# A change to a kernel

A Trainium2 kernel in raw Bass. Each change is traced through the code before it is run; then its result is given, and at the end why.

## The inputs

From the reference program:

~~~python
kernel_name = 'mk_seq_preln_d1_jaxref_r2_728c2d'
_drawn_inputs = setup_inputs
def setup_inputs(seed: int=0):
    np.random.seed(seed)
    _w = jnp.asarray
    def _L0_attn_setup():
        import jax, jax.numpy as jnp
        import numpy as np
        FP32_EPS = 1.1920929e-07
        def rms_norm(x):
            return x * jax.lax.rsqrt(jnp.mean(x * x, axis=-1, keepdims=True) + FP32_EPS)
        key = jax.random.key(seed)
        k1, k2, k3, k4 = jax.random.split(key, 4)
        n_embd, n_qkv = (512, 512)
        B, T = (4, 4096)
        def casted_init(k, out_f, in_f):
            s = 3.0 ** 0.5 * in_f ** (-0.5)
            return jax.random.uniform(k, (out_f, in_f), jnp.float32, -s, s)
        return {'x': jax.random.normal(k1, (B, T, n_embd), jnp.float32), 'w_qkv': casted_init(k2, 3 * n_qkv, n_embd), 'w_swiglu': casted_init(k3, 2 * n_embd, n_qkv), 'w_out': casted_init(k4, n_embd, n_embd)}
    _L0_attn_in = _L0_attn_setup()
    def _L0_ffn_setup():
        import jax, jax.numpy as jnp
        import numpy as np
        E = 8
        K = 2
        B, S, H = (4, 1024, 512)
        key = jax.random.key(seed)
        k1, k2, k3 = jax.random.split(key, 3)
        hidden_states = jax.random.normal(k1, (B, S, H), dtype=jnp.float32)
        weight = jax.random.normal(k2, (E, H, H), dtype=jnp.float32) * 0.02
        bias = jnp.zeros((E, H), dtype=jnp.float32)
        router_weight = jax.random.normal(k3, (E, H), dtype=jnp.float32) * 0.01
        router_bias = jnp.zeros((E,), dtype=jnp.float32)
        return {'hidden_states': hidden_states, 'weight': weight, 'bias': bias, 'router_weight': router_weight, 'router_bias': router_bias}
    _L0_ffn_in = _L0_ffn_setup()
    _d = {'L0_attn_x': _L0_attn_in['x'], 'L0_attn_w_qkv': _L0_attn_in['w_qkv'], 'L0_attn_w_swiglu': _L0_attn_in['w_swiglu'], 'L0_attn_w_out': _L0_attn_in['w_out'], 'L0_ffn_weight': _L0_ffn_in['weight'], 'L0_ffn_bias': _L0_ffn_in['bias'], 'L0_ffn_router_weight': _L0_ffn_in['router_weight'], 'L0_ffn_router_bias': _L0_ffn_in['router_bias']}
    _x0 = _d['L0_attn_x']
    _d['L0_attn_x'] = jax.random.normal(jax.random.fold_in(jax.random.key(seed), 1), (8, 1024, 512), dtype=_x0.dtype)
    del _x0
    return _d
def setup_inputs(seed=0):
    import zlib
    import numpy as np
    out = dict(_drawn_inputs(seed))
    spreads = {'L0_ffn_bias': (0.0, 0.1), 'L0_ffn_router_bias': (0.0, 0.1)}
    factors = {'L0_attn_w_qkv': 2.906}
    for name, (base, spread) in spreads.items():
        noise = np.random.default_rng([zlib.crc32(name.encode()), seed]).standard_normal(out[name].shape)
        drawn = base * np.exp(spread * noise) if base else spread * noise
        out[name] = jnp.asarray(drawn.astype(out[name].dtype))
    for name, factor in factors.items():
        out[name] = (out[name] * factor).astype(out[name].dtype)
    return out
~~~

## The kernel

This version passes the check below. Parts that the changes do not touch are left out, as marked.

~~~python
import numpy as np
import concourse.bass as bass
from concourse import mybir
from contextlib import ExitStack
T = 64
H = 512
E = 8
NP = E * (E - 1) // 2
PAIRS = [(a, b) for a in range(E) for b in range(a + 1, E)]
FIRST = [0] + [sum(E - 1 - c for c in range(a + 1)) for a in range(E - 1)]
BLK = 8
EARLY = 16
LATE = T + NP - 1 - EARLY
STRIDE = 10240
ROW = 528
LN_EPS = 1e-05
RMS_EPS = 1.1920929e-07
Q1 = 1.0 + RMS_EPS
Q0 = LN_EPS * RMS_EPS
MAGIC = 12582912.0
HALF = 0.5 - 1.0 / 256.0
NSR = 8
def build_program(nc, x, wq, wk, wv, wu, wg, wo, wm, bm, wr, br, consts, out):
    f32, f32r = mybir.dt.float32, mybir.dt.float32r
    bf16, u32, i32 = mybir.dt.bfloat16, mybir.dt.uint32, mybir.dt.int32
    ALU = mybir.AluOpType
    ACT = mybir.ActivationFunctionType
    AX = mybir.AxisListType
    NB = T // BLK
    NJ = EARLY + LATE
    Z = T - 1
    EB = NB - 2
# ... lines 33 to 39 left out
    x1d = nc.dram_tensor("x1_scratch", [T * 128, ROW], f32).ap()
    x1v = x1d.rearrange("(t p) h -> t p h", p=128)
# ... lines 42 to 47 stand in the diff
            return ctx.enter_context(nc.sbuf_tensor(name, shape, dt))
        def sem(name):
            return ctx.enter_context(nc.semaphore(name))
        R = sb("R", [128, E * 4096], f32r)
        F = sb("F", [128, 8 * 512], f32r)
        B = sb("B", [128, 28 * 512 + 32])
        def blk(n, m=1):
            at = n * 512 + (32 if n >= 18 else 0)
            return B[:, at:at + m * 512]
        Rf, Ff = R[:, :].bitcast(f32), F[:, :].bitcast(f32)
        X = [blk(0), blk(1), blk(2)]
# ... lines 59 to 69 left out
        at0 = 20 * 512 + 32
        XG = [B[:, at0 + n * ROW:at0 + (n + 1) * ROW] for n in range(NXG)]
# ... lines 72 to 78 stand in the diff
            return F[:, n * 512:(n + 1) * 512], Ff[:, n * 512:(n + 1) * 512]
        def w3(slot, part, k, lo=0, n=512):
            at = slot * 4096 + part * 2048 + k * 512 + lo
            return R[:, at:at + n]
        ident = sb("ident", [128, 128])
        one = sb("one", [128, 1])
        ones = one[:, 0:1].broadcast_to([128, 128])
# ... lines 86 to 97 left out
        qrow = sb("qrow", [128, NP])
        qnum = sb("qnum", [128, NP])
        jcol = sb("jcol", [128, 1])
# ... lines 101 to 116 left out
        L = sb("L", [128, E, 2 * BLK])
        pot = sb("pot", [128, T], u32)
        rtmp = sb("rtmp", [128, 4 * E * BLK])
        m12 = sb("m12", [128, E * BLK], bf16)
        PM = sb("PM", [128, NP * BLK], bf16)
# ... lines 122 to 128 stand in the diff
        TA = [pG, pU]
        YB = [pK, pV, pQ]
        s = {n: sem("s_" + n) for n in (
# ... lines 132 to 138 stand in the diff
        dix0 = sem("d_ix0")
        dx1st = [sem(f"d_x1st{n}") for n in range(2)]
        dua = sem("d_ua")
        dub = [sem(f"d_ub{n}") for n in range(2)]
        dust = [sem(f"d_ust{n}") for n in range(4)]
# ... lines 144 to 150 stand in the diff
        def nth(i, ring):
            return 16 * (i // ring + 1)
        home = [ST[0], ST[1], blk(16, 4), blk(8, 4), ST[0], ST[1]]
        def HS(u):
            at = 6 * 4096 + (u % 4) * 1024
            return R[:, at:at + 512], R[:, at + 512:at + 1024]
# ... lines 157 to 163 stand in the diff
                    e.wait_ge(s["xs"], i - 2)
                    e.wait_ge(s["xx"], i - 2)
                e.dma_start(X[i % 3], xd[i]).then_inc(dx[i % 3], 16)
# ... lines 167 to 175 left out
            def pair_bias_load():
                e.wait_ge(s["wlo"], 6)
                for a in range(E - 1):
                    n = E - 1 - a
                    e.dma_start(SU[0][FIRST[a]:FIRST[a] + n, :],
                                bm[a:a + 1, :].broadcast_to([n, H])).then_inc(dpbl, 16)
                    e.dma_start(SU[1][FIRST[a]:FIRST[a] + n, :], bm[a + 1:E, :]).then_inc(dpbl, 16)
            def pair_bias_store():
                e.wait_ge(s["pb"], 1)
                e.dma_start(pbd, SU[0][0:NP, :]).then_inc(dpbs, 16)
# ... lines 186 to 194 left out
            def unit_store(u):
                a, b, k = UNITS[u]
                e.wait_ge(s["ul"], u + 1)
# ... lines 198 to 239 stand in the diff
            load_w(0)
            load_w(1)
            load_x(1)
            e.wait_ge(s["setup"], 5)
            for n in range(5):
                e.dma_start(ixd.rearrange("(n p j) o -> n p (j o)", n=5, p=128)[n], zt).then_inc(dix0, 16)
# ... lines 246 to 254 left out
            for i in range(T):
# ... lines 256 to 263 left out
                if i == 3:
                    pair_bias_store()
# ... lines 266 to 273 stand in the diff
            store(Z - 1)
            for t in range(3, 7):
                load_pair(t)
            store(Z)
            load_pair(7)
            for t in range(8, NJ):
# ... lines 280 to 286 stand in the diff
            def pool_x(i):
                r = i % NSR
# ... lines 289 to 291 left out
                p.tensor_scalar(r1[:, r:r + 1], pr[:, r, 0:1], 1.0, None, ALU.add).then_inc(s["r1"], 1)
                if i:
                    p.wait_ge(s["XT"], i)
                p.tensor_scalar(XS, X[i % 3], nm[:, r:r + 1], pr[:, r, 1:2], ALU.add, ALU.mult).then_inc(s["xs"], 1)
# ... lines 296 to 298 left out
                p.tensor_scalar(XX[i % 4], X[i % 3], nm[:, r:r + 1], r1[:, r:r + 1],
                                ALU.add, ALU.mult).then_inc(s["xx"], 1)
            def rms(i, j):
                r = i % NSR
                p.wait_ge(s[f"sq{j}"], i + 1)
                p.tensor_scalar(sa[:, r, j:j + 1], ss[:, r, j:j + 1], 1.0 / H, RMS_EPS,
                                ALU.mult, ALU.add).then_inc(s[f"ra{j}"], 1)
# ... lines 306 to 312 left out
            def yl(i):
# ... lines 314 to 316 left out
                p.tensor_tensor(fr(3)[0], DD, fr(2)[1], ALU.subtract).then_inc(s["yl"], 1)
# ... lines 318 to 327 left out
            def pair_bias():
                p.wait_ge(dpbl, 16 * 2 * (E - 1))
                p.tensor_tensor(SU[0][0:NP, :], SU[0][0:NP, :], SU[1][0:NP, :], ALU.add).then_inc(s["pb"], 1)
            def unit_add(u):
# ... lines 332 to 334 left out
                p.wait_ge(dub[u % 2], nth(u, 2))
# ... lines 336 to 339 left out
                p.tensor_tensor(SU[u % 2], UA[:, k * 512:(k + 1) * 512], UB[u % 2], ALU.add).then_inc(s["ua"], 1)
            def unit_lo(u):
                hi, lo = HS(u)
                p.wait_ge(s["uh"], u + 1)
                p.tensor_tensor(lo, SU[u % 2], hi.bitcast(f32), ALU.subtract).then_inc(s["ul"], 1)
            def place(t):
                if t % BLK == 0:
                    p.wait_ge(s["rt"], placed[t // BLK])
                if t == 0:
                    p.wait_ge(dix0, 80)
# ... lines 350 to 365 stand in the diff
                p.indirect_dma_start(XG[J % NXG], None, x1d[0:have, :], bass.IndirectOffsetOnAxis(ap=idx[:, J:J + 1], axis=0),
                                     bounds_check=have - 1, oob_is_err=False).then_inc(dg[J % NXG], 16)
            def scatter(J):
                p.wait_ge(s["ya"], J + 1)
                p.indirect_dma_start(od, bass.IndirectOffsetOnAxis(ap=idx[:, J:J + 1], axis=0), YO[J % 3], None,
# ... lines 371 to 374 left out
            sent = 0
            for i in range(T):
# ... lines 377 to 390 left out
                for b in range(EB + 1):
                    if i > RM_I[b]:
                        for _ in range(4):
                            if sent < BLK * (b + 1):
                                place(sent)
                                sent += 1
            yl(Z)
            x2n(Z - 1)
# ... lines 399 to 407 stand in the diff
                    for _ in range(2):
# ... lines 409 to 414 stand in the diff
        def scalar_program(a):
# ... lines 416 to 418 left out
            def unit_hi(u):
                hi, lo = HS(u)
                a.wait_ge(s["ua"], u + 1)
                if u >= 4:
                    a.wait_ge(dust[u % 4], nth(u - 4, 4))
                a.activation(hi, SU[u % 2], ACT.Copy).then_inc(s["uh"], 1)
            def xh(i):
                a.wait_ge(s["XT"], i + 1)
                if i:
                    a.wait_ge(s["Qm"], i)
                a.activation(fr(0)[0], pX[:, :], ACT.Copy).then_inc(s["xh"], 1)
            def sq(i, j):
                r = i % NSR
                a.wait_ge(s["Km" if j == 0 else "Qm"], i + 1)
# ... lines 433 to 557 left out
        def vector_program(v):
# ... lines 559 to 579 left out
            def kv(i):
# ... lines 581 to 584 left out
                v.tensor_tensor(KVT, WT, pV[:, :], ALU.mult).then_inc(s["kv"], 1)
# ... lines 586 to 621 left out
            def hl(i):
                v.wait_ge(s["hh"], i + 1)
                v.tensor_tensor(fr(5)[0], pH[:, :], fr(4)[1], ALU.subtract).then_inc(s["hl"], 1)
            def x1(i):
                r = i % NSR
                v.wait_ge(s["Om"], i + 1)
                v.wait_ge(s["xx"], i + 1)
                if i >= 2:
                    v.wait_ge(dx1st[i % 2], nth(i - 2, 2))
                v.scalar_tensor_tensor(out=X1[i % 2], in0=XX[i % 4], scalar=nm[:, r:r + 1], in1=pO[:, :],
                                       op0=ALU.subtract, op1=ALU.add).then_inc(s["x1"], 1)
# ... lines 633 to 638 left out
                v.tensor_scalar(a2[:, r:r + 1], mv2[:, r, 1:2], LN_EPS, None, ALU.add).then_inc(s["ln"], 1)
            def x2l(i):
                v.wait_ge(s["x2t"], i + 1)
                v.tensor_tensor(fr(7)[0], pH[:, :], fr(6)[1], ALU.subtract).then_inc(s["x2l"], 1)
            def lg(i):
                v.wait_ge(s["LTT"], i + 1)
                if i + 4 in RM_I:
# ... lines 646 to 651 stand in the diff
                v.wait_ge(s["gh"], J + 1)
                v.tensor_tensor(fr(2 * (J % 2) + 1)[0], TA[J % 2][:, :], fr(2 * (J % 2))[1],
                                ALU.subtract).then_inc(s["gl"], 1)
            def xb(J):
                if J == 0:
# ... lines 657 to 663 stand in the diff
                v.tensor_tensor(x1_, x1_, B[:, bass.ds(at, 512)], ALU.add).then_inc(s["xb"], 1)
            def ya(J):
                v.wait_ge(s["MM"], J + 1)
                v.wait_ge(s["xb"], J + 1)
                if J >= 3:
                    v.wait_ge(dout[J % 3], nth(J - 3, 3))
                else:
                    v.wait_ge(s[("den", "y", "HT")[J]], T)
                v.tensor_tensor(YO[J % 3], YB[J % 3][:, :], XG[J % NXG][:, 0:512], ALU.add).then_inc(s["ya"], 1)
            done = [0]
            def ready():
                if done[0]:
                    v.wait_ge(s["rt"], done[0])
                done[0] += 1
            def route(b):
# ... lines 679 to 696 left out
                    v.tensor_reduce(mx, Ls.rearrange("p e t -> p t e"), AX.X, ALU.max).then_inc(s["rt"], 1)
# ... lines 698 to 703 left out
                    v.tensor_tensor(en(t1), en(t1), revb, ALU.mult).then_inc(s["rt"], 1)
                    yield
                    ready()
                    v.tensor_reduce(k1, en(t1).rearrange("p e t -> p t e"), AX.X, ALU.max).then_inc(s["rt"], 1)
# ... lines 708 to 713 left out
                v.tensor_tensor(m12[:, :], M1, t1, ALU.add).then_inc(s["rt"], 1)
                yield
                P3, M3 = en(PM[:, :]), en(m12[:, :])
                for c in range(E - 1):
                    ready()
                    w = E - 1 - c
                    v.tensor_tensor(P3[:, FIRST[c]:FIRST[c] + w, :], M3[:, c:c + 1, :].broadcast_to([128, w, n]),
                                    M3[:, c + 1:E, :], ALU.mult).then_inc(s["rt"], 1)
                    yield
                ready()
                v.tensor_tensor_scan(INC[:, :], seg[:, :], PM[:, :], 0.0, ALU.mult, ALU.add).then_inc(s["rt"], 1)
                yield "ranks"
                ready()
                v.wait_ge(s["RM"], b + 1)
                at = rtmp[:, 0:NP * n]
                v.tensor_tensor(at, pX[:, 288:288 + NP * n], PM[:, :], ALU.mult).then_inc(s["rt"], 1)
                yield
                if b >= EB:
                    ready()
                    v.tensor_copy(cnt[:, :], pX[:, 160:160 + NP]).then_inc(s["rt"], 1)
                    yield
                ready()
                v.tensor_tensor(CAR[:, :], CAR[:, :], en(INC[:, :])[:, :, n - 1], ALU.add).then_inc(s["rt"], 1)
                yield
                row = rtmp[:, NP * n:NP * n + n]
                ready()
                v.tensor_reduce(row, en(at).rearrange("p q t -> p t q"), AX.X, ALU.add).then_inc(s["rt"], 1)
                yield
                ready()
# ... lines 743 to 751 stand in the diff
                v.tensor_scalar(f, cnt[:, :], 1.0 / 128, (127.0 / 128 if late else 0.0) - HALF,
                                ALU.mult, ALU.add).then_inc(s["rt"], 1)
                yield
                ready()
                v.tensor_scalar(f, f, MAGIC, MAGIC, ALU.add, ALU.subtract).then_inc(s["rt"], 1)
# ... lines 757 to 763 stand in the diff
                    yield
                    ready()
                    v.tensor_scalar(col, col, -1.0, float(LATE), ALU.mult, ALU.add).then_inc(s["rt"], 1)
                    yield
                    ready()
                    v.tensor_scalar(c, qnum[:, :], col, None, ALU.is_lt).then_inc(s["rt"], 1)
                    yield
# ... lines 771 to 802 stand in the diff
                ready()
                v.tensor_scalar(gb, beg, jcol[:, 0:1], None, ALU.is_le).then_inc(s["rt"], 1)
                yield
                ready()
# ... lines 807 to 875 stand in the diff
                yield from table(1)
            def early_block():
                yield from route(EB)
# ... lines 879 to 882 left out
            v.memset(one[:, :], 1.0).then_inc(s["setup"], 1)
# ... lines 884 to 893 left out
            routing = [iter(())]
# ... lines 895 to 901 stand in the diff
                    if i == BLK * b + BLK - 1 + 5:
                        routing[0] = early_block() if b == EB else route(b)
                m = 2 if i >= BLK * EB + BLK - 1 + 5 else 1
# ... lines 905 to 929 left out
                if i >= 4:
                    lg(i - 4)
                    if i in RM_I:
                        held[0] = False
# ... lines 934 to 940 stand in the diff
                    side(m)
                if i == 0:
                    split_lo(3)
                if i == 1:
                    v.wait_ge(s["wrh"], 1)
                    v.tensor_tensor(wrr[:, :, E:2 * E], wrs[:, :, :], wrf[:, :, 0:E],
                                    ALU.subtract).then_inc(s["wrl"], 1)
# ... lines 948 to 950 left out
            x2l(Z - 2)
# ... lines 952 to 958 stand in the diff
            x2l(Z - 1)
            x1(Z)
            for J in range(NJ):
# ... lines 962 to 964 left out
                if 1 < J + 1 < NJ:
                    gl(J + 1)
                if J == 2:
# ... lines 968 to 979 stand in the diff
                    ins = pe.transpose(dst[:, k * 128:(k + 1) * 128], src[:, k * 128:(k + 1) * 128], ident[:, :])
                return ins
            def token_mm(bank, slot, hi, lo):
# ... lines 983 to 988 left out
            def pe_x(i):
# ... lines 990 to 998 left out
                transposes(pX, XS).then_inc(s["XT"], 1)
# ... lines 1000 to 1034 left out
            def om(i):
# ... lines 1036 to 1040 left out
                token_mm(pO, 5, fr(4)[0], fr(5)[0]).then_inc(s["Om"], 1)
            def pe_r(i):
# ... lines 1043 to 1046 left out
                transposes(pH, X2[i % 2]).then_inc(s["XR"], 1)
            def pe_lg(i):
# ... lines 1049 to 1053 left out
                pe.wait_ge(s["xl"], min(i + 4, Z) + 1)
                if i + 3 in RM_I:
# ... lines 1056 to 1061 stand in the diff
                                    start=(n == 0), stop=(n == 7))
                ins.then_inc(s["LG"], 1)
            def pe_lt(i):
                pe.wait_ge(s["lt"], i + 1)
                pe.wait_ge(s["xl"], min(i + 5, Z) + 1)
                pe.transpose(pX[:, 256:256 + 2 * E], LT[:, :], ident[0:2 * E, 0:2 * E]).then_inc(s["LTT"], 1)
            def ranks(b):
# ... lines 1069 to 1077 left out
                pe.matmul(rk, trib[:, :], PM[:, :], start=True, stop=False)
                pe.matmul(rk, oneb[:, :], CAR[:, :].unsqueeze(2).broadcast_to([128, NP, n]), start=False, stop=False)
                pe.matmul(rk, oneb[:, :], q80[:, :].unsqueeze(2).broadcast_to([128, NP, n]), start=False, stop=False)
                pe.matmul(rk, oneb[:, :], INC[:, :], start=False, stop=True).then_inc(s["RM"], 1)
# ... lines 1082 to 1089 stand in the diff
                    pe.wait_ge(s["gl"], J - 1)
                else:
                    pe.wait_ge(s["h"], T)
                transposes(TA[J % 2], XN[J % 2]).then_inc(s["GT"], 1)
            def mm(J):
                if J == 0:
# ... lines 1096 to 1102 stand in the diff
                if J < 3:
                    pe.wait_ge(s[("scw", "sckv", "den")[J]], T)
# ... lines 1105 to 1113 left out
                ins.then_inc(s["MM"], 1)
# ... lines 1115 to 1141 left out
            pe_lt(Z - 3)
            gm(Z)
# ... lines 1144 to 1149 stand in the diff
            om(Z)
            pe_r(Z - 1)
            pe_lg(Z - 1)
            for J in range(NJ):
# ... lines 1154 to 1162 left out
                    pe_lt(Z)
                if J == RM_J:
# ... lines 1165 to 1176 stand in the diff
            sync_program(e)
# ... lines 1178 to 1189 left out
def kernel(**inputs):
# ... lines 1191 to 1194 left out
    def give(name, a):
        a = np.ascontiguousarray(a)
        arrays[name] = a
        aps[name] = nc.dram_tensor(name, a.shape, mybir.dt.from_np(a.dtype), kind="ExternalInput").ap()
        return aps[name]
# ... lines 1200 to 1206 left out
    consts = {
        "ident": give("c_ident", np.eye(128, dtype=np.float32)),
        "tri": give("c_tri", ((ar[:, None] < ar[None, :]).astype(np.float32) - 1).astype(bf)),
        "oneb": give("c_one", np.ones((128, 128), bf)),
        "rev": give("c_rev", np.tile(np.arange(E, 0, -1, dtype=np.float32), (128, 1))),
# ... lines 1212 to 1218 stand in the diff
    x = give("in_x", inputs["L0_attn_x"])
    wq, wk, wv = [give(f"in_w{n}", wqkv[i * H:(i + 1) * H].T) for i, n in enumerate("qkv")]
    wu, wg = [give(f"in_w{n}", wsw[i * H:(i + 1) * H].T) for i, n in enumerate("ug")]
    wo = give("in_wo", np.asarray(inputs["L0_attn_w_out"]).T)
# ... lines 1223 to 1230 left out
~~~

## The check

Each version is built for the chip and then run in the instruction-level simulator with its race detector on. The run must end, and the outputs must be finite and agree with the reference within bounds. A version can fail by a data race, a semaphore race, a deadlock, NaN or inf, wrong values, a read of memory that it has not written, or a refusal by the build. The simulator fills memory that was never written with NaN and refuses most reads of bytes that still belong to an earlier tile.

## Change 1, to the kernel above

~~~diff
--- before.py
+++ after.py
@@ -42,6 +42,7 @@
     pwd = nc.dram_tensor("pair_weights", [NP, 128, 4096], f32).ap()
     pbd = nc.dram_tensor("pair_biases", [NP, H], f32).ap()
     ixd = nc.dram_tensor("token_scratch", [NP * STRIDE, 1], i32).ap()
+    ixr = ixd.rearrange("(r c) o -> r (c o)", c=128)
     ctx = ExitStack()
     with ctx:
         def sb(name, shape, dt=f32):
@@ -72,7 +73,10 @@
         at0 += NXG * ROW
         idx = B[:, at0:at0 + NJ].bitcast(u32)
         at0 = 27 * 512 + 32
-        tw, tb, tp, tr_, tf = [B[0:1, at0 + n * NJ:at0 + (n + 1) * NJ].bitcast(i32) for n in range(5)]
+        tc, tw = [B[0:1, at0 + n * NJ:at0 + (n + 1) * NJ].bitcast(i32) for n in range(2)]
+        at0 += 2 * NJ
+        idi = B[0:LATE, at0:at0 + 128].bitcast(i32)
+        idf = B[0:LATE, at0 + 128:at0 + 256]
         XN = [blk(26), TH_]
         YO = [CW, CKV, S1]
         def fr(n):
@@ -122,7 +126,9 @@
         INC = sb("INC", [128, NP * BLK], bf16)
         CAR = sb("CAR", [128, NP], bf16)
         cnt = sb("cnt", [128, NP])
-        tkn = sb("tkn", [128, NP + 1])
+        tkn, runq, newq = [sb(n, [128, NP]) for n in ("tkn", "runq", "newq")]
+        early = sb("early", [128, 2 + NP])
+        rowi = sb("rowi", [128, 1], u32)
         pK, pV, pQ, pG, pU, pO, pX, pH = [
             ctx.enter_context(nc.psum_tensor(n, [128, 512], f32))
             for n in ["pK", "pV", "pQ", "pG", "pU", "pO", "pX", "pH"]]
@@ -132,7 +138,7 @@
             "setup stat bns xl kv scw sckv den rec y s1 h hl x1 bn2 ln x2l lg rt wlo wrl gl xb ya "
             "whi xh sq0 sq1 expk expq yh th hh x2t lt wrh gh xn uh "
             "pr r1 xs xx ra0 rr0 ra1 rr1 nq yl pr2 x2n ua ul pb "
-            "XT Km Vm Qm TW TKV TQ Gm Um HT Om XR LG LTT RM TT GT MM").split()}
+            "XT Km Vm Qm TW TKV TQ Gm Um HT Om XR LG LTT RM TT IT GT MM").split()}
         dx = [sem(f"d_x{n}") for n in range(3)]
         dw = [sem(f"d_w{n}") for n in range(6)]
         dconst = [sem(f"d_const{n}") for n in range(2)]
@@ -144,7 +150,7 @@
         dpbl = sem("d_pbl")
         dpbs = sem("d_pbs")
         dscat = [sem(f"d_scat{n}") for n in range(2)]
-        did = [sem(f"d_id{n}") for n in range(8)]
+        did = [sem(f"d_id{n}") for n in range(2)]
         dwb = [sem(f"d_wb{n}") for n in range(8)]
         dg = [sem(f"d_g{n}") for n in range(NXG)]
         dout = [sem(f"d_out{n}") for n in range(3)]
@@ -157,7 +163,7 @@
         def units(i):
             return [u for u in (2 * (i - U0), 2 * (i - U0) + 1) if 0 <= u < NU]
         RM_I = [BLK * b + BLK - 1 + 7 for b in range(NB - 2)] + [BLK * EB + BLK - 1 + 6]
-        TT_I, RM_J, TT_J = Z, 5, 9
+        TT_I, RM_J, TT_J, IT_J = Z, 5, 9, 11
         def sync_program(e):
             def load_x(i):
                 if i >= 3:
@@ -198,42 +204,25 @@
                 at = 6 * 4096 + (u % 4) * 1024
                 e.dma_start(pwd[u // 4].rearrange("p (s k n) -> p s k n", s=2, k=4)[:, :, k, :],
                             Rf[:, at:at + 1024].rearrange("p (s n) -> p s n", s=2)).then_inc(dust[u % 4], 16)
-            def load_ids(t):
-                if t == 0:
-                    e.wait_ge(dscat[0], 16 * BLK * (EB + 1))
-                if t == EARLY:
-                    e.wait_ge(dscat[1], 16 * (T - BLK * (EB + 1)))
-                row = e.value_load(tr_[0:1, t:t + 1], min_val=0, max_val=NP * STRIDE - 128)
-                e.dma_start(idx[:, t:t + 1].bitcast(i32), ixd[bass.ds(row, 128), :]).then_inc(did[t % 8], 16)
             def load_pair(t):
                 if t == 0:
                     for u in range(NU - 4, NU):
                         e.wait_ge(dust[u % 4], nth(u, 4))
                     e.wait_ge(dpbs, 16)
-                    e.wait_ge(s["xx"], T)
                 if 2 <= t < 8:
                     e.wait_ge(s[("Km", "Vm", "Qm", "Gm", "Um", "Om")[t - 2]], T)
-                if t == 3:
-                    e.wait_ge(s["XT"], T)
-                if t == 4:
-                    e.wait_ge(s["kv"], T)
-                    e.wait_ge(s["TW"], T)
-                if t == 5:
-                    e.wait_ge(s["TKV"], T)
-                if t == 6:
-                    e.wait_ge(s["TQ"], T)
-                if t == 7:
-                    e.wait_ge(s["yl"], T)
                 if t >= 8:
                     e.wait_ge(s["MM"], t - 7)
                     e.wait_ge(s["xb"], t - 7)
-                pair = e.value_load(tp[0:1, t:t + 1], min_val=0, max_val=NP - 1)
-                new = e.value_load(tf[0:1, t:t + 1], min_val=0, max_val=1)
-                at = e.value_load(tb[0:1, t:t + 1], min_val=0, max_val=7 * 512)
-                e.dma_start(B[:, bass.ds(at, 512)], pbd[bass.ds(pair, 1), :].broadcast_to([128, H]),
-                            cond=new).then_inc(dwb[t % 8], 16)
-                to = e.value_load(tw[0:1, t:t + 1], min_val=0, max_val=7 * 4096)
-                e.dma_start(Rf[:, bass.ds(to, 4096)], pwd[bass.ds(pair, 1), :, :].rearrange("o p n -> p (o n)"),
+                code = e.value_load(tc[0:1, t:t + 1], min_val=0, max_val=NP * 16 - 1)
+                slot, new, pair = code % 8, (code // 8) % 2, code // 16
+                e.dma_start(Rf[:, bass.ds(slot * 4096, 4096)],
+                            pwd[bass.ds(pair, 1), :, :].rearrange("o p n -> p (o n)"),
+                            cond=new, max_dma_last_dim=2048).then_inc(dwb[t % 8], 16)
+                if t < 8:
+                    for name in (("TQ",), ("yl",), ("xx",), (), (), ("XT",), ("kv", "TW"), ("TKV",))[t]:
+                        e.wait_ge(s[name], T)
+                e.dma_start(B[:, bass.ds(slot * 512, 512)], pbd[bass.ds(pair, 1), :].broadcast_to([128, H]),
                             cond=new).then_inc(dwb[t % 8], 16)
             load_x(0)
             e.dma_start(ident[:, :], consts["ident"]).then_inc(dconst[0], 16)
@@ -266,8 +255,6 @@
                 for u in units(i + 1):
                     unit_load(u)
             e.wait_ge(s["rt"], tab_done[0])
-            for t in range(8):
-                load_ids(t)
             load_pair(0)
             load_pair(1)
             load_pair(2)
@@ -280,7 +267,6 @@
                 if t == EARLY:
                     e.wait_ge(s["rt"], tab_done[1])
                 load_pair(t)
-                load_ids(t)
             for t in range(NJ - 3, NJ):
                 e.wait_ge(dout[t % 3], nth(t, 3))
         def pool_program(p):
@@ -350,16 +336,24 @@
                     p.wait_ge(dconst[1], 176)
                 p.indirect_dma_start(ixd, bass.IndirectOffsetOnAxis(ap=pot[:, t:t + 1], axis=0),
                                      tok[:, t:t + 1], None).then_inc(dscat[t // (BLK * (EB + 1))], 16)
+            def read_ids(late):
+                lo, nj = (BLK * (EB + 1), LATE) if late else (0, EARLY)
+                hi = T if late else BLK * (EB + 1)
+                p.wait_ge(dscat[late], 16 * (hi - lo))
+                p.wait_ge(s["rt"], rows_made[late])
+                p.indirect_dma_start(idi[0:nj, :], None, ixr,
+                                     bass.IndirectOffsetOnAxis(ap=rowi[0:nj, 0:1], axis=0)).then_inc(did[late], 16)
             def gather(J):
                 if J == 0:
+                    p.wait_ge(s["rt"], ids_made[0])
                     for t in (BLK * (EB + 1) - 2, BLK * (EB + 1) - 1):
                         p.wait_ge(dx1st[t % 2], nth(t, 2))
                     p.wait_ge(s["ua"], NU)
                     p.wait_ge(s["ul"], NU)
                 if J == EARLY:
+                    p.wait_ge(s["rt"], ids_made[1])
                     for t in (T - 2, T - 1):
                         p.wait_ge(dx1st[t % 2], nth(t, 2))
-                p.wait_ge(did[J % 8], nth(J, 8))
                 if J >= NXG:
                     p.wait_ge(s["ya"], J - NXG + 1)
                 have = T * 128 if J >= EARLY else 128 * BLK * (EB + 1)
@@ -399,9 +393,11 @@
             while sent < BLK * (EB + 1):
                 place(sent)
                 sent += 1
+            read_ids(0)
             for J in range(NXG - 1):
                 gather(J)
             x2n(Z)
+            asked = NJ
             for J in range(1, NJ):
                 scatter(J - 1)
                 if J > RM_J:
@@ -409,6 +405,10 @@
                         if sent < T:
                             place(sent)
                             sent += 1
+                            if sent == T:
+                                asked = J
+                if J == asked + 1:
+                    read_ids(1)
                 if J + NXG - 2 < NJ:
                     gather(J + NXG - 2)
             scatter(NJ - 1)
@@ -646,6 +646,8 @@
                     v.wait_ge(s["RM"], RM_I.index(i + 4) + 1)
                 if i + 4 == TT_I:
                     v.wait_ge(s["TT"], 1)
+                if i == Z - 2:
+                    v.wait_ge(s["IT"], 1)
                 v.tensor_reduce(L[:, :, i % (2 * BLK)], pX[:, 256:256 + 2 * E].rearrange("p (s e) -> p e s", e=E),
                                 AX.X, ALU.add).then_inc(s["lg"], 1)
             def gl(J):
@@ -657,7 +659,7 @@
                     v.wait_ge(s["rt"], tab_done[0])
                 if J == EARLY:
                     v.wait_ge(s["rt"], tab_done[1])
-                at = v.value_load(tb[0:1, J:J + 1], min_val=0, max_val=7 * 512)
+                at = v.value_load(tw[0:1, J:J + 1], min_val=0, max_val=7) * 512
                 v.wait_ge(dwb[J % 8], 2 * nth(J, 8))
                 v.wait_ge(s["xn"], J + 1)
                 x1_ = XG[J % NXG][:, 0:512]
@@ -743,9 +745,15 @@
                 v.tensor_copy(pot[:, b * n:(b + 1) * n], row).then_inc(s["rt"], 1)
                 yield
             def table(late):
-                c, f, end, beg, ro, ge, gb = [rtmp[:, k * 32:k * 32 + NP] for k in range(7)]
-                col, pc, rc = [rtmp[:, 224 + k:225 + k] for k in range(3)]
+                f, end, beg, c, ge, gb, hold = [rtmp[:, k * 32:k * 32 + NP] for k in range(7)]
+                col, sl, fl = [rtmp[:, 224 + k:225 + k] for k in range(3)]
+                c3 = rtmp[:, 228:231]
+                q4 = PM[:, 0:6 * NP].bitcast(f32).rearrange("p (a q) -> p a q", a=3)
+                o4 = INC[:, 0:6 * NP].bitcast(f32).rearrange("p (a q) -> p a q", a=3)
+                ise, cume = early[:, 2:2 + NP], hold
+                nrun, big = early[:, 0:1], early[:, 1:2]
                 j0, nj = (EARLY, LATE) if late else (0, EARLY)
+                now = slice(j0, j0 + nj)
                 if not late:
                     v.wait_ge(s["ul"], NU)
                 ready()
@@ -757,7 +765,10 @@
                 yield
                 if late:
                     ready()
-                    v.tensor_tensor(f, f, tkn[:, 0:NP], ALU.subtract).then_inc(s["rt"], 1)
+                    v.tensor_tensor(f, f, tkn[:, :], ALU.subtract).then_inc(s["rt"], 1)
+                    yield
+                    ready()
+                    v.tensor_scalar(f, f, 1.0, None, ALU.max).then_inc(s["rt"], 1)
                     yield
                     ready()
                     v.tensor_reduce(col, f, AX.X, ALU.add).then_inc(s["rt"], 1)
@@ -771,32 +782,73 @@
                     ready()
                     v.tensor_tensor(f, f, c, ALU.add).then_inc(s["rt"], 1)
                     yield
-                ready()
-                v.tensor_tensor_scan(end, ones[:, 0:NP], f, 0.0, ALU.mult, ALU.add).then_inc(s["rt"], 1)
-                yield
+                    ready()
+                    v.tensor_tensor(ge, f, ise, ALU.mult).then_inc(s["rt"], 1)
+                    yield
+                    ready()
+                    v.tensor_tensor(gb, f, ge, ALU.subtract).then_inc(s["rt"], 1)
+                    yield
+                    ready()
+                    v.tensor_tensor_scan(c, ones[:, 0:NP], ge, 0.0, ALU.mult, ALU.add).then_inc(s["rt"], 1)
+                    yield
+                    ready()
+                    v.tensor_tensor_scan(end, ones[:, 0:NP], gb, c[:, NP - 1:NP], ALU.mult, ALU.add).then_inc(s["rt"], 1)
+                    yield
+                    ready()
+                    v.tensor_tensor(c, c, end, ALU.subtract).then_inc(s["rt"], 1)
+                    yield
+                    ready()
+                    v.tensor_tensor(c, c, ise, ALU.mult).then_inc(s["rt"], 1)
+                    yield
+                    ready()
+                    v.tensor_tensor(end, end, c, ALU.add).then_inc(s["rt"], 1)
+                    yield
+                else:
+                    ready()
+                    v.tensor_tensor_scan(end, ones[:, 0:NP], f, 0.0, ALU.mult, ALU.add).then_inc(s["rt"], 1)
+                    yield
                 ready()
                 v.tensor_tensor(beg, end, f, ALU.subtract).then_inc(s["rt"], 1)
                 yield
                 if late:
                     ready()
-                    v.tensor_tensor(c, tkn[:, 0:NP], beg, ALU.subtract).then_inc(s["rt"], 1)
-                    yield
-                    ready()
-                    v.scalar_tensor_tensor(out=ro, in0=c, scalar=128.0, in1=qrow[:, :],
-                                           op0=ALU.mult, op1=ALU.add).then_inc(s["rt"], 1)
+                    v.tensor_tensor(c, tkn[:, :], beg, ALU.subtract).then_inc(s["rt"], 1)
+                    yield
+                    ready()
+                    v.tensor_tensor(q4[:, 0, :], c, qrow[:, :], ALU.add).then_inc(s["rt"], 1)
                     yield
                 else:
                     ready()
                     v.tensor_scalar(c, beg, -1.0, float(EARLY), ALU.mult, ALU.add).then_inc(s["rt"], 1)
                     yield
                     ready()
-                    v.scalar_tensor_tensor(out=tkn[:, 0:NP], in0=c, scalar=0.0, in1=f,
+                    v.scalar_tensor_tensor(out=tkn[:, :], in0=c, scalar=0.0, in1=f,
                                            op0=ALU.max, op1=ALU.min).then_inc(s["rt"], 1)
                     yield
                     ready()
-                    v.scalar_tensor_tensor(out=ro, in0=beg, scalar=-128.0, in1=qrow[:, :],
-                                           op0=ALU.mult, op1=ALU.add).then_inc(s["rt"], 1)
-                    yield
+                    v.tensor_scalar(ise, tkn[:, :], 0.0, None, ALU.is_gt).then_inc(s["rt"], 1)
+                    yield
+                    ready()
+                    v.tensor_tensor_scan(cume, ones[:, 0:NP], ise, 0.0, ALU.mult, ALU.add).then_inc(s["rt"], 1)
+                    yield
+                    ready()
+                    v.tensor_copy(nrun, cume[:, NP - 1:NP]).then_inc(s["rt"], 1)
+                    yield
+                    ready()
+                    v.tensor_scalar(runq[:, :], cume, 5.0, None, ALU.add).then_inc(s["rt"], 1)
+                    yield
+                    ready()
+                    v.tensor_copy(newq[:, :], ise).then_inc(s["rt"], 1)
+                    yield
+                    ready()
+                    v.tensor_tensor(q4[:, 0, :], qrow[:, :], beg, ALU.subtract).then_inc(s["rt"], 1)
+                    yield
+                ready()
+                v.tensor_copy(q4[:, 1, :], qnum[:, :]).then_inc(s["rt"], 1)
+                yield
+                ready()
+                v.tensor_copy(q4[:, 2, :], runq[:, :]).then_inc(s["rt"], 1)
+                yield
                 ready()
                 v.tensor_scalar(ge, end, jcol[:, 0:1], None, ALU.is_le).then_inc(s["rt"], 1)
                 yield
@@ -807,69 +859,84 @@
                 v.tensor_tensor(gb, gb, ge, ALU.subtract).then_inc(s["rt"], 1)
                 yield
                 ready()
-                v.tensor_reduce(pc, ge, AX.X, ALU.add).then_inc(s["rt"], 1)
-                yield
-                ready()
-                v.tensor_tensor(gb, gb, ro, ALU.mult).then_inc(s["rt"], 1)
-                yield
-                ready()
-                v.tensor_reduce(col, gb, AX.X, ALU.add).then_inc(s["rt"], 1)
-                yield
-                ready()
-                v.scalar_tensor_tensor(out=rc, in0=jcol[:, 0:1], scalar=128.0, in1=col,
+                v.tensor_tensor(o4, q4, gb.unsqueeze(1).broadcast_to([128, 3, NP]), ALU.mult).then_inc(s["rt"], 1)
+                yield
+                ready()
+                v.tensor_reduce(c3, o4, AX.X, ALU.add).then_inc(s["rt"], 1)
+                yield
+                ready()
+                v.tensor_tensor(rowi[:, :], c3[:, 0:1], jcol[:, :], ALU.add).then_inc(s["rt"], 1)
+                yield
+                ready()
+                v.scalar_tensor_tensor(out=ge, in0=beg, scalar=jcol[:, 0:1], in1=newq[:, :],
+                                       op0=ALU.is_equal, op1=ALU.mult).then_inc(s["rt"], 1)
+                yield
+                ready()
+                v.tensor_reduce(fl, ge, AX.X, ALU.add).then_inc(s["rt"], 1)
+                yield
+                ready()
+                v.tensor_scalar(sl, c3[:, 2:3], 0.125, 1.0 / 16 - 0.5, ALU.mult, ALU.add).then_inc(s["rt"], 1)
+                yield
+                ready()
+                v.tensor_scalar(sl, sl, MAGIC, MAGIC, ALU.add, ALU.subtract).then_inc(s["rt"], 1)
+                yield
+                ready()
+                v.scalar_tensor_tensor(out=sl, in0=sl, scalar=-8.0, in1=c3[:, 2:3],
+                                       op0=ALU.mult, op1=ALU.add).then_inc(s["rt"], 1)
+                yield
+                ready()
+                v.scalar_tensor_tensor(out=col, in0=c3[:, 1:2], scalar=16.0, in1=sl,
+                                       op0=ALU.mult, op1=ALU.add).then_inc(s["rt"], 1)
+                yield
+                ready()
+                v.scalar_tensor_tensor(out=col, in0=fl, scalar=8.0, in1=col,
                                        op0=ALU.mult, op1=ALU.add).then_inc(s["rt"], 1)
                 yield "rows"
-                prow, run = PM[0:1, 0:2 * nj].bitcast(f32), INC[0:1, 0:2 * nj].bitcast(f32)
-                fr_, b8 = rtmp[0:1, 0:nj], rtmp[0:1, 80:80 + nj]
-                now = slice(j0, j0 + nj)
                 ready()
                 v.wait_ge(s["TT"], 1 + late)
-                v.tensor_copy(prow, pX[0:1, 288:288 + nj]).then_inc(s["rt"], 1)
-                yield
-                ready()
-                v.tensor_copy(tr_[:, now], pX[0:1, 384:384 + nj]).then_inc(s["rt"], 1)
-                yield
-                ready()
-                v.tensor_copy(tp[:, now], prow).then_inc(s["rt"], 1)
-                yield
-                ready()
-                v.tensor_tensor(run[:, 1:nj], prow[:, 1:nj], prow[:, 0:nj - 1], ALU.not_equal).then_inc(s["rt"], 1)
-                yield
-                ready()
-                v.memset(run[:, 0:1], 1.0).then_inc(s["rt"], 1)
-                yield
-                ready()
-                v.tensor_copy(tf[:, now], run).then_inc(s["rt"], 1)
-                yield
-                ready()
-                v.tensor_tensor_scan(fr_, one[0:1, 0:1].broadcast_to([1, nj]), run,
-                                     tkn[0:1, NP:NP + 1] if late else -1.0, ALU.mult, ALU.add).then_inc(s["rt"], 1)
+                v.tensor_copy(tc[:, now], pX[0:1, 288:288 + nj]).then_inc(s["rt"], 1)
+                yield
+                ready()
+                v.tensor_copy(tw[:, now], pX[0:1, 384:384 + nj]).then_inc(s["rt"], 1)
                 yield
                 if not late:
                     ready()
-                    v.tensor_copy(tkn[0:1, NP:NP + 1], fr_[:, nj - 1:nj]).then_inc(s["rt"], 1)
-                    yield
-                ready()
-                v.tensor_scalar(b8, fr_, 0.125, 1.0 / 16 - 0.5, ALU.mult, ALU.add).then_inc(s["rt"], 1)
-                yield
-                ready()
-                v.tensor_scalar(b8, b8, MAGIC, MAGIC, ALU.add, ALU.subtract).then_inc(s["rt"], 1)
-                yield
-                ready()
-                v.scalar_tensor_tensor(out=b8, in0=b8, scalar=-8.0, in1=fr_,
-                                       op0=ALU.mult, op1=ALU.add).then_inc(s["rt"], 1)
-                yield
-                ready()
-                v.tensor_scalar(tb[:, now], b8, 512.0, None, ALU.mult).then_inc(s["rt"], 1)
-                yield
-                ready()
-                v.tensor_scalar(run, b8, 2.0, -8.0, ALU.is_ge, ALU.mult).then_inc(s["rt"], 1)
-                yield
-                ready()
-                v.tensor_tensor(b8, b8, run, ALU.add).then_inc(s["rt"], 1)
-                yield
-                ready()
-                v.tensor_scalar(tw[:, now], b8, 6.0, 4096.0, ALU.add, ALU.mult).then_inc(s["rt"], 1)
+                    v.tensor_scalar(big, nrun, 8.5, None, ALU.is_ge).then_inc(s["rt"], 1)
+                    yield
+                    ready()
+                    v.tensor_scalar(c, qnum[:, :], 1.0, nrun, ALU.add, ALU.add).then_inc(s["rt"], 1)
+                    yield
+                    ready()
+                    v.tensor_tensor(c, c, cume, ALU.subtract).then_inc(s["rt"], 1)
+                    yield
+                    ready()
+                    v.tensor_tensor(ge, cume, c, ALU.subtract).then_inc(s["rt"], 1)
+                    yield
+                    ready()
+                    v.tensor_tensor(ge, ge, ise, ALU.mult).then_inc(s["rt"], 1)
+                    yield
+                    ready()
+                    v.tensor_tensor(c, c, ge, ALU.add).then_inc(s["rt"], 1)
+                    yield
+                    ready()
+                    v.tensor_tensor(col, nrun, big, ALU.mult).then_inc(s["rt"], 1)
+                    yield
+                    ready()
+                    v.tensor_scalar(runq[:, :], c, col, 5.0, ALU.add, ALU.add).then_inc(s["rt"], 1)
+                    yield
+                    ready()
+                    v.tensor_scalar(c, ise, -1.0, 1.0, ALU.mult, ALU.add).then_inc(s["rt"], 1)
+                    yield
+                    ready()
+                    v.tensor_scalar(newq[:, :], c, big, None, ALU.max).then_inc(s["rt"], 1)
+                    yield
+                ready()
+                v.wait_ge(did[late], 16)
+                v.tensor_copy(idf[0:nj, :], idi[0:nj, :]).then_inc(s["rt"], 1)
+                yield "ids"
+                ready()
+                v.wait_ge(s["IT"], 1 + late)
+                v.tensor_copy(idx[:, now], pX[:, 288:288 + nj]).then_inc(s["rt"], 1)
                 yield
             def last_block():
                 yield from route(NB - 1)
@@ -895,7 +962,7 @@
             held = [False]
             def side(m=1):
                 for _ in range(m):
-                    if not held[0] and next(routing[0], None) in ("ranks", "rows"):
+                    if not held[0] and next(routing[0], None) in ("ranks", "rows", "ids"):
                         held[0] = True
             for i in range(T):
                 for b in range(EB + 1):
@@ -934,7 +1001,7 @@
                         side(6)
                     if i == TT_I:
                         held[0] = False
-                        side(15)
+                        side(2)
                     side(m)
                 if i:
                     hc(i - 1)
@@ -952,7 +1019,10 @@
             lg(Z - 3)
             x1(Z - 1)
             hc(Z)
+            side(11)
             lg(Z - 2)
+            held[0] = False
+            side(1)
             hl(Z)
             gl(0)
             gl(1)
@@ -968,12 +1038,12 @@
                     lg(Z)
                     routing[0] = last_block()
                     held[0] = False
-                if J in (RM_J + 1, TT_J + 1):
+                if J in (RM_J + 1, TT_J + 1, IT_J + 1):
                     held[0] = False
                 side(8)
                 xb(J)
                 ya(J)
-            assert done[0] == tab_done[1], (done[0], tab_done)
+            assert done[0] == ids_made[1], (done[0], ids_made)
         def tensor_program(pe):
             def transposes(dst, src):
                 for k in range(4):
@@ -1056,6 +1126,8 @@
                     pe.wait_ge(s["rt"], ranks_read[RM_I.index(i + 3)])
                 if i + 3 == TT_I:
                     pe.wait_ge(s["rt"], rows_made[0] + 2)
+                if i == Z - 1:
+                    pe.wait_ge(s["rt"], ids_made[0])
                 for n in range(8):
                     ins = pe.matmul(pX[0:2 * E, 0:128], wrr[:, n % 4, :],
                                     fr(6 + n // 4)[0][:, n % 4 * 128:(n % 4 + 1) * 128],
@@ -1082,8 +1154,12 @@
             def rows(late):
                 nj = LATE if late else EARLY
                 pe.wait_ge(s["rt"], rows_made[late])
-                pe.transpose(pX[0:1, 288:288 + nj], rtmp[0:nj, 225:226], ident[0:nj, 0:nj])
-                pe.transpose(pX[0:1, 384:384 + nj], rtmp[0:nj, 226:227], ident[0:nj, 0:nj]).then_inc(s["TT"], 1)
+                pe.transpose(pX[0:1, 288:288 + nj], rtmp[0:nj, 224:225], ident[0:nj, 0:nj])
+                pe.transpose(pX[0:1, 384:384 + nj], rtmp[0:nj, 225:226], ident[0:nj, 0:nj]).then_inc(s["TT"], 1)
+            def ids(late):
+                nj = LATE if late else EARLY
+                pe.wait_ge(s["rt"], ids_made[late] - 1)
+                pe.transpose(pX[:, 288:288 + nj], idf[0:nj, :], ident[0:nj, 0:nj]).then_inc(s["IT"], 1)
             def gt(J):
                 pe.wait_ge(s["xn"], J + 1)
                 if J >= 2:
@@ -1096,7 +1172,7 @@
                     pe.wait_ge(s["rt"], tab_done[0])
                 if J == EARLY:
                     pe.wait_ge(s["rt"], tab_done[1])
-                at = pe.value_load(tw[0:1, J:J + 1], min_val=0, max_val=7 * 4096)
+                at = pe.value_load(tw[0:1, J:J + 1], min_val=0, max_val=7) * 4096
                 hi, lo = fr(2 * (J % 2))[0], fr(2 * (J % 2) + 1)[0]
                 bank = YB[J % 3]
                 pe.wait_ge(dwb[J % 8], 2 * nth(J, 8))
@@ -1144,6 +1220,7 @@
             pe_lg(Z - 2)
             um(Z)
             pe_lt(Z - 2)
+            ids(0)
             pe_h(Z)
             gt(0)
             gt(1)
@@ -1165,12 +1242,15 @@
                     ranks(NB - 1)
                 if J == TT_J:
                     rows(1)
-        base = [24 * b for b in range(NB - 1)] + [24 * (NB - 2) + 25 + 29]
+                if J == IT_J:
+                    ids(1)
+        base = [24 * b for b in range(NB - 1)] + [24 * (NB - 2) + 25 + 40]
         marks_made = [n + 20 for n in base]
         ranks_read = [n + (22 if b >= EB else 21) for b, n in enumerate(base)]
         placed = [n + (25 if b >= EB else 24) for b, n in enumerate(base)]
-        rows_made = [placed[EB] + 14, placed[NB - 1] + 18]
-        tab_done = [placed[EB] + 29, placed[NB - 1] + 32]
+        rows_made = [placed[EB] + 26, placed[NB - 1] + 33]
+        tab_done = [rows_made[0] + 2, rows_made[1] + 2]
+        ids_made = [placed[EB] + 40, placed[NB - 1] + 37]
         block = ctx.enter_context(nc.Block())
         @block.sync
         def _(e):
@@ -1212,7 +1292,7 @@
         "seg": give("c_seg", seg.reshape(128, NP * BLK).astype(bf)),
         "tok": give("c_tok", (ar[:, None] + 128 * np.arange(T)[None, :]).astype(np.int32)),
         "q80": give("c_q80", np.tile(STRIDE // 128 * q, (128, 1)).astype(bf)),
-        "qrow": give("c_qrow", np.tile(STRIDE * q, (128, 1))),
+        "qrow": give("c_qrow", np.tile(STRIDE // 128 * q, (128, 1))),
         "qnum": give("c_qnum", np.tile(q, (128, 1))),
         "jcol": give("c_jcol", ar[:, None].astype(np.float32)),
     }
~~~

### Trace

1. The hunks, in order:
 - `ixr`: view of `ixd` as rows of 128.
 - Block 27 of B: five index rows become `tc, tw`, plus `idi`, `idf` on partitions 0 to 74.
 - New SBUF: `runq`, `newq`, `early`, `rowi`. `tkn` shrinks to NP columns.
 - New semaphore `IT`. `did` shrinks from 8 to 2. New constant `IT_J = 11`.
 - Sync: `load_ids` is gone, and `load_pair` decodes `code` and splits its waits between the weight and bias DMAs.
 - Pool: `read_ids(late)` gathers token rows, and `gather` waits `ids_made`.
 - Vector: `lg` waits `IT` at Z-2, `xb` scales `tw`, `table` is rewritten, and the `side` counts change.
 - Tensor: `pe_lg` waits `ids_made[0]`, `rows` moves its columns, `ids` is added, and `mm` scales `tw`.
 - Constants: `base`, `rows_made`, `tab_done`, `ids_made`, and `qrow` in units of 128.

2. Sizes. NP = 28, LATE = 64 + 28 - 1 - 16 = 75, NJ = 91. Block 27 starts at 13856. `tc, tw` take 182 columns, then `idi` 128 and `idf` 128, in all 438 of 512. `q4` and `o4` take 6*28 = 168 bf16 of the 224 in PM and INC, which is 84 fp32 = 3*28. In `rtmp`, `hold` ends at column 220, `col, sl, fl` sit at 224 to 226, `c3` at 228 to 230, of 256. Everything fits and nothing overlaps.

3. The code word. `col` = 16*pair + 8*new + slot, at most 27*16 + 15 = 447, the bound `NP * 16 - 1`. The slot comes from `run/8 + 1/16 - 0.5` rounded by MAGIC: run 5 gives 0.1875, rounded 0, slot 5; run 8 gives 0.5625, rounded 1, slot 0. The first run is 1 + 5 = 6, so the early slots go 6, 7, 0, 1, 2, 3, 4, 5.

4. Do the moved bias waits still match the slots? Slot 6 is guarded by `TQ`, 7 by `yl`, 0 by `xx`, 3 by `XT`, 4 by `kv` and `TW`, 5 by `TKV`. The old table had slots 0, 1, 2 first, with `xx` at t = 0 and `XT` at t = 3 for slot 3, `kv`/`TW` for 4, `TKV` for 5, `TQ` for 6, `yl` for 7. The assignment is the same after rotation. Weight slots were 6, 7, 0, ... before (`tw` = b8 + 6, less 8 if b8 is at least 2), so their waits stand in place.

5. Semaphore `rt` is counted by position, so the operations per table must equal the constants. First the old code, to test the method. Early, up to `yield "rows"`: f, magic, end, beg, c, tkn, ro, ge, gb, gb-ge, pc, gb*ro, col, rc = 14, which is `placed[EB] + 14`. After it: prow, tr_, tp, run, memset, tf, fr_, tkn, three b8, tb, run, b8, tw = 15, giving 29. Both match. Old late: 14 less the three early ones (c, tkn, ro), plus sub, reduce, col, is_lt, add, c, ro = 18, which also matches.

6. New late table up to `"rows"`:
 - f, magic: 2.
 - `f - tkn`, max with 1, reduce, col, is_lt, add: 8.
 - ge, gb, scan c, scan end, c - end, c*ise, end + c: 15.
 - beg: 16. c and `q4[:, 0, :]`: 18. `q4` rows 1 and 2: 20.
 - ge, gb, gb - ge: 23.
 - o4, c3, rowi, ge, fl, sl, sl, sl, col, col: 33.
 `rows_made[1] = placed[NB-1] + 33` matches. Then tc, tw, idf, idx make 37, matching `ids_made[1]`.

7. New early table up to `"rows"`:
 - f, magic: 2. Scan end: 3. beg: 4.
 - The else branch: c (5), tkn (6), ise (7), cume (8), nrun (9), runq (10), newq (11), `q4[:, 0, :]` (12).
 - `q4[:, 1, :]` and `q4[:, 2, :]`: 14.
 - ge, gb, gb - ge: 17.
 - The same ten as in step 6: 27.
 The constant says `rows_made = [placed[EB] + 26, ...]`. The disagreement is one.

8. Is one of those operations without a `ready()` or an increment? Each line of the branch, from `v.tensor_scalar(ise, ...)` through `v.tensor_copy(nrun, ...)`, `runq`, `newq` and `q4[:, 0, :]`, has its own `ready()` and `.then_inc(s["rt"], 1)`. The shared part is 2 + 1 + 2 + 3 + 10 = 18. Late adds 15 for 33, agreeing with its constant. Early adds 1 + 8 = 9 for 27. The shared part is thus confirmed by the late constant, and the excess lies in the early branch.

9. After the early `"rows"`: tc, tw; then big, c, c - cume, ge, ge*ise, c + ge, col, runq, c, newq = 10; then idf, idx. That is 14, so the early table makes 27 + 14 = 41. `ids_made[0]` is `placed[EB] + 40`, and `base` also adds 40 for the last block.

10. What the builder then meets. `ready` adds one to `done[0]` per operation. With `placed[EB]` = 144 + 25 = 169, the early table ends at 210, route(NB-1) at 235, and the late table at 272. The constants give base[7] = 209, placed[7] = 234, `ids_made[1]` = 271. The line `assert done[0] == ids_made[1], (done[0], ids_made)` compares 272 with 271 and raises while the vector program is being built.

11. Could the early generator be dropped one step short, so that the totals agree? At i = Z, `held[0] = False` and `side(2)` emit tc and tw, then `side(m)` twice with m = 2, then `side(11)`: 17 steps for the 13 up to `"ids"`. The hold is then cleared, and `side(1)` emits the idx copy before `routing[0] = last_block()`. All 41 are emitted if `"rows"` is reached before TT_I. The other `side` calls of iterations 60 to 63 are partly left out, so that arrival is not fully printed. A late arrival would leave the schedule broken as well, since `lg` waits `TT` and `IT` at fixed places.

12. What the constant would do without the assert. `rows(0)` waits 26, before `fl` is folded into `col` by operation 27. Unless another wait covers operation 27, the PE would transpose `col` while VectorE rewrites it, a race on `rtmp`. `ids(0)` waits `ids_made[0] - 1` = 39 operations, before the idf copy, which is the 40th. These come only after a successful build.

13. Remaining places. `read_ids` gathers `idi` with `rowi`, written before `"rows"`, after all of that half's `dscat` increments. The late rewrite of `rowi` comes after the early `did[0]` wait on VectorE. `nrun` and `col` are [128, 1] fp32 scalar operands, which VectorE may take. PM and INC are reused only after `s["RM"]` has been waited for in `route`. None of these gives an earlier failure.

14. Weighing. The early operation count is 27 against a constant of 26, and it carries through to the final assertion as 272 against 271. That happens on every build, before any simulation, so the race of step 12 is not reached. The forecast is a stop at build time by the kernel's own count check. The left-out `side` calls are the main uncertainty.

Verdict before the run: the build refuses it (chance of passing: 4 in 100).

### Result

The version failed with a data race.

~~~text
PsumBankConflict: PSUM bank conflict (core 0): PE WRITE(pX) and the earlier DVE READ(pX) both use PSUM bank 6, partitions 0-31, and nothing orders them: the earlier instruction is DVE instruction #1970 and engine PE is only synchronized with DVE instructions through #1969.
Prior Instruction I-16608 : DVE TensorCopy wait:S[s_rt]>=197 out=[dt.int32@B_set+13947:[[14368, 1], [1, 16]]] in=[dt.float32@pX_set+384:[[512, 1], [1, 16]]]  update:S[s_rt]++1
Current Instruction I-27348 :  PE Matmult wait:S[s_rt]>=197 out=[dt.float32@pX_set:[[512, 16], [1, 128]]] in=[dt.float32r@F_set+3072:[[4096, 128], [1, 128]], dt.float32r@wrr_set:[[64, 128], [1, 16]]] start_tensor_calc=True stop_tensor_calc=False tile_size=(128, 32) tile_position=(0, 0) 
~~~

## Trying a fix

Step 7 found it: 27 early operations, not 26. PE's wait of 197 counts only the `tc` copy; the `tw` copy makes 198. Step 10's assertion passes because the late `"rows"` misses its release at J = 10, dropping the last `idx` copy: 271. Repair both counts and `TT_J`.

~~~diff
--- before.py
+++ after.py
@@ -164,5 +164,5 @@
             return [u for u in (2 * (i - U0), 2 * (i - U0) + 1) if 0 <= u < NU]
         RM_I = [BLK * b + BLK - 1 + 7 for b in range(NB - 2)] + [BLK * EB + BLK - 1 + 6]
-        TT_I, RM_J, TT_J, IT_J = Z, 5, 9, 11
+        TT_I, RM_J, TT_J, IT_J = Z, 5, 10, 11
         def sync_program(e):
             def load_x(i):
@@ -1245,11 +1245,11 @@
                 if J == IT_J:
                     ids(1)
-        base = [24 * b for b in range(NB - 1)] + [24 * (NB - 2) + 25 + 40]
+        base = [24 * b for b in range(NB - 1)] + [24 * (NB - 2) + 25 + 41]
         marks_made = [n + 20 for n in base]
         ranks_read = [n + (22 if b >= EB else 21) for b, n in enumerate(base)]
         placed = [n + (25 if b >= EB else 24) for b, n in enumerate(base)]
-        rows_made = [placed[EB] + 26, placed[NB - 1] + 33]
+        rows_made = [placed[EB] + 27, placed[NB - 1] + 33]
         tab_done = [rows_made[0] + 2, rows_made[1] + 2]
-        ids_made = [placed[EB] + 40, placed[NB - 1] + 37]
+        ids_made = [placed[EB] + 41, placed[NB - 1] + 37]
         block = ctx.enter_context(nc.Block())
         @block.sync
~~~

`pe_lg` now waits for 198, past `tw`. After `"ranks"`, `side(8)` makes five route steps and 27 late table steps by J = 9, so `"rows"` falls at J = 10. The releases at 11 and 12 then emit `tc`, `tw`, `idf`, and `idx`; the count becomes 272 on both sides. The PE waits at the ends of J = 10 and 11 look free of cycles. Left-out waits and late routing values, not yet reached, are the risk. Chance of passing: 77 in 100.

The patched version passed the check.

The run passes: the bank conflict is gone, and the assertion holds at the new count of 272, which bears out both recounts; the patched version was not run on a chip. The patch cures the fault. It keeps all of the change: three constants rise by one, and `TT_J` moves `rows(1)` from the end of J = 9 to the end of J = 10 and VectorE's release from J = 10 to J = 11. The forecast's freedom from cycles rested in part on left-out waits. `TT_J` was not tested alone.

## Why change 1 failed

A wait on `rt` orders the PE only after the counted increments, so unless another wait covers the last read of `pX`, the count has to include it. Before the change, 14 + 2 covered both reads, `prow` and `tr_`. A hold needs a release after its yield: one that clears `held` earlier is lost.

On a chip, the PSUM page of the Trainium skill says, TensorE writing and VectorE reading one bank and quadrant together raises `PSUM_COLLISION` and can return wrong data.

The trace in hindsight. Steps 7 to 9 found the real miscount, 27 against 26 and 41 against 40. Step 10 then went wrong: it took 272 for `done[0]`, assuming that the late generator runs to its end. Step 11 tested only the early generator.

Running `side(8)` by hand from J = 2 would have shown it. `"ranks"` comes at J = 4, the table stands at 27 after J = 9, and `"rows"` falls at J = 10, after `held` was cleared there. The release at `IT_J + 1` = 12 yields only tc, tw and idf. The total is 271, so the assert passes.

Step 12 named possible races on `rtmp` and `idf` but did not visit `pe.wait_ge(s["rt"], rows_made[0] + 2)`, the wait in the message. Those two pairs were not reported. The patched version has the corrected counts, so it has neither. Step 14 repeated step 10's 272 against 271 and wrongly put the build stop on every build.

To carry over. When operations are added to a generator stepped by fixed `side` counts, recount every position constant and also run the hold and release schedule to its last yield. A final count assert can hold because a missing increment cancels a wrong constant.
